# A change to a kernel

A Trainium2 kernel in raw Bass. Each change is traced through the code before it is run; then its result is given, and at the end why.

## The inputs

From the reference program:

~~~python
kernel_name = 'mk_metaformer_d1_conv_nchw256_r4_d8863b'
~~~

The reference program's inputs, by name, type and shape:

~~~text
x: float32 [16, 64, 56, 56]
L0_conv_weight: float32 [64, 64, 3, 3]
L0_conv_bias: float32 [64]
L0_ffn_W_gat: float32 [64, 16]
L0_ffn_att_src: float32 [4, 4]
L0_ffn_att_dst: float32 [4, 4]
L0_ffn_b_gat: float32 [16]
L0_ffn_ln_gamma: float32 [16]
L0_ffn_ln_beta: float32 [16]
L0_ffn_W1: float32 [4, 64, 128]
L0_ffn_b1: float32 [4, 128]
L0_ffn_W2: float32 [4, 128, 64]
L0_ffn_b2: float32 [4, 64]
L0_ffn_edge_index: int32 [2, 262144]
~~~

## The kernel

This version passes the check below. Parts that the changes do not touch are left out, as marked.

~~~python
from contextlib import ExitStack, contextmanager
import concourse.bass as bass
from concourse import mybir
F32 = mybir.dt.float32
BF16 = mybir.dt.bfloat16
F16 = mybir.dt.float16
I32 = mybir.dt.int32
U32 = mybir.dt.uint32
U16 = mybir.dt.uint16
ALU = mybir.AluOpType
ACT = mybir.ActivationFunctionType
AX = mybir.AxisListType
P = 128
B, CH, HGT, WID = 16, 64, 56, 56
# ... lines 15 to 20 left out
M = B * HGT * WID
TOK = 112
TOK_TILES = HALF // TOK
GROUP = 36
FLAT = B * CH * HGT * WID
GROUPS_P = -(-FLAT // (GROUP * P))
QCHUNKS = 17
QGROUPS = GROUPS_P // QCHUNKS
FLAT_P = GROUPS_P * GROUP
assert QCHUNKS * QGROUPS == GROUPS_P
# ... lines 31 to 35 left out
ECOLS = EDGES // P
HEADS, DIM = 4, 4
FEAT = HEADS * DIM
ROW = FEAT + 2 * HEADS
VALS = FEAT + HEADS
# ... lines 41 to 44 left out
NQ = M // P
SORT_TILES = 64
SG = ECOLS // SORT_TILES
# ... lines 48 to 53 left out
U = 4
UNIT_RUN_BITS = 7
UG = 4
G = UG * U
# ... lines 58 to 64 stand in the diff
ALL_PLACES = PLACES + SG * RUN_COLS
assert 1 << RUN_BITS == RUN and 1 << UNIT_RUN_BITS == U * P // RUN == P
BLKS = NB + 1
EXPERTS, HID = 4, 128
# ... lines 69 to 77 left out
def link(eng, instr, sig):
    instr.then_inc(sig.sem, 1)
    sig.k += 1
    eng.wait_ge(sig.sem, sig.value)
def hold(eng, sem, value, turns):
    eng.wait_ge(sem, value)
    eng.sem_inc(turns, 1)
@contextmanager
def rolled(eng, start, stop, sig, per_trip):
    first = sig.value
    with eng.Fori(start, stop) as i:
        sig.base, sig.k = (i - start) * per_trip + first, 0
        yield i
        assert sig.k == per_trip, sig.k
    sig.base, sig.k = first + (stop - start) * per_trip, 0
def build(nc, x, conv_w, conv_b, w_gat, att_src, att_dst, b_gat, ln_g, ln_b, w1, b1, w2, b2, edges, out):
    ctx = ExitStack()
    with ctx:
        def sb(name, shape, dt=F32):
            return ctx.enter_context(nc.sbuf_tensor(name, shape, dt))
        def sems(names):
            return {n: ctx.enter_context(nc.semaphore(n)) for n in names.split()}
# ... lines 100 to 103 left out
        x1_d = dram("x1_d", [B * CHUNKS, P, CHUNK])
        t_d = dram("t_d", [B * CHUNKS, P, CHUNK])
        mlp_d = dram("mlp_d", [B * CHUNKS, 2, P, 2, CHUNK])
        node_d = dram("node_d", [M, ROW])
        edge_d = dram("edge_d", [P * ALL_PLACES, RUN * FIELDS], F16)
        blk_d = dram("blk_d", [P * ID_W], I32)
        gate_d = dram("gate_d", [NQ // GQ, GQ, 3 * EXPERTS, P], BF16)
# ... lines 111 to 119 left out
        eps_t = sb("eps_t", [P, 1])
        scratch_i = sb("scratch_i", [P, P], I32)
        cbias = sb("cbias", [P, 1])
        proj = sb("proj", [P, 2, ROW])
        att = sb("att", [P, 2, FEAT])
        attw = sb("attw", [P, FEAT])
        vecs = sb("vecs", [P, 3, FEAT])
# ... lines 127 to 134 left out
        with ExitStack() as ph:
            def tb(name, shape, dt=F32):
                return ph.enter_context(nc.sbuf_tensor(name, shape, dt))
# ... lines 138 to 143 left out
            X, D = [], []
# ... lines 145 to 149 left out
            dev = tb("dev", [TOK, TOK_TILES, 2])
# ... lines 151 to 214 left out
            def _(sp):
# ... lines 216 to 218 left out
                for h in range(2):
# ... lines 220 to 222 left out
                    sp.dma_start(proj[a:a + CH, h, 0:FEAT], w_gat).then_inc(s["weights_loaded"], 16)
                    sp.dma_start(w1s[a:a + CH], w1.rearrange("e d f -> d e f")).then_inc(s["weights_loaded"], 16)
                for k, v in enumerate((b_gat, ln_g, ln_b)):
                    sp.dma_start(vecs[:, k, :], v.rearrange("(k f) -> k f", k=1).broadcast_to([P, FEAT])).then_inc(s["weights_loaded"], 16)
                for k, v in enumerate((att_src, att_dst)):
                    sp.dma_start(att[:, k, :], v.rearrange("(k h) d -> k (h d)", k=1).broadcast_to([P, FEAT])).then_inc(s["weights_loaded"], 16)
# ... lines 229 to 234 left out
                def load_x(b, k):
                    for h in range(2):
                        sp.dma_start(X[k][h * CH:(h + 1) * CH].rearrange("p c n -> p (c n)"), pixels(x, b, h)).then_inc(s[f"x_loaded{k}"], 16)
# ... lines 238 to 251 left out
                for k in range(2):
                    sp.wait_ge(s[f"xn_stored{k}"], B // 2 * 32)
# ... lines 254 to 268 left out
                for k in range(2):
                    sp.wait_ge(s[f"q_stored{k}"], (QCHUNKS + 1 - k) // 2 * 16)
                def load_c(b, k):
                    for h in range(2):
# ... lines 273 to 275 left out
                        sp.dma_start(X[k][h * CH:(h + 1) * CH].rearrange("p c n -> p (c n)"), pixels(x, b, h)).then_inc(s[f"c_loaded{k}"], 16)
# ... lines 277 to 280 left out
                def store_pair(i, more):
                    for k in range(2):
                        b = i * 2 + k
                        hold(sp, s["summed"], b + 1, s["sp_turns"])
                        sp.dma_start(x1_d[bass.ds(b * CHUNKS, CHUNKS)].rearrange("c p n -> p c n"), X[k]).then_inc(s[f"x1_stored{k}"], 16)
# ... lines 286 to 288 left out
                        sp.dma_start(t_d[bass.ds(b * CHUNKS, CHUNKS)].rearrange("c p n -> p c n"), D[k]).then_inc(s[f"t_stored{k}"], 16)
# ... lines 290 to 299 left out
                for k in range(2):
                    sp.wait_ge(s[f"x1_stored{k}"], B // 2 * 16)
                    sp.wait_ge(s[f"t_stored{k}"], B // 2 * 16)
                sp.wait_ge(s["rows_stored"], B * 32)
                sp.wait_ge(s["blk_stored"], 16)
            @block.gpsimd
            def _(pool):
                step = Signal(s["pstep"])
# ... lines 308 to 354 left out
                for k in range(2):
                    pool.wait_ge(sent[k], SG // 2 * RUN_COLS * 16)
# ... lines 357 to 361 left out
            def variance_of(pe, k, done):
                squares = S[:].rearrange("p c n -> p (c n)")
                for j in range(TOK_TILES):
                    mm = pe.matmul(C[0:TOK, k, VAR_AT + j * 2:VAR_AT + (j + 1) * 2], squares[:, j * TOK:(j + 1) * TOK],
                                   halves[:].rearrange("p (h c) -> p h c", h=2)[:, :, 0], start=True, stop=True)
                mm.then_inc(done, 1)
# ... lines 368 to 374 left out
            def _(pe):
                pe.wait_ge(s["const_ready"], 1)
                pe.wait_ge(s["counted"], 1)
                n = NB * SG // 4
# ... lines 379 to 387 left out
                def sort_step(g, k, j):
                    if j == 0 and not (isinstance(g, int) and g < 2):
                        pe.wait_ge(s["group_out"], g - 1)
                    pe.wait_ge(s["spread_steps"], g * 2 + j + 1)
                    fields = wide_rec[:, j].rearrange("p v c t -> p (v c) t")
                    for t in range(STEP):
                        mm = pe.matmul(C[:, k, 0:FIELDS * SLOT_COLS], hot_lo[:, j, :, t], fields[:, :, t],
                                       start=(j == 0 and t == 0), stop=(j == 1 and t == STEP - 1))
                    mm.then_inc(s["step_sums"], 1)
                def norm_pair(i):
                    for k in range(2):
# ... lines 399 to 402 left out
                        mean_of(pe, X[k], s["mean_ready"])
                        pe.wait_ge(s["squared"], b + 1)
                        variance_of(pe, k, s["var_ready"])
# ... lines 406 to 408 left out
                with pe.Fori(1, B // 2) as i:
                    norm_pair(i)
                for k in range(2):
                    for j in range(2):
                        sort_step(k, k, j)
                with pe.Fori(1, SG // 4) as i:
# ... lines 415 to 420 stand in the diff
                        for t in range(TAPS):
                            r0 = c * CHUNK_ROWS + t // 3
                            mm = pe.matmul(A[:, c, 0:CHUNK], cw_t[:, t, :], Q[k][:, r0:r0 + CHUNK_ROWS, t % 3:t % 3 + WID],
                                           start=(t == 0), stop=(t == TAPS - 1))
                    mm.then_inc(s["conv_done"], 1)
                def project(b, k):
                    if not (isinstance(b, int) and b == 0):
                        pe.wait_ge(s["rows_ready"], b)
                    tokens = D[k].rearrange("p c n -> p (c n)")
                    for j in range(TOK_TILES):
                        mm = pe.matmul(C[0:TOK, 2 + j // 7, (j % 7) * 2 * ROW:(j % 7 + 1) * 2 * ROW],
                                       tokens[:, j * TOK:(j + 1) * TOK], proj[:].rearrange("p s f -> p (s f)"), start=True, stop=True)
# ... lines 433 to 452 stand in the diff
                    image_pair(i)
                image_pair(B // 2 - 1, True)
                project(B - 1, 1)
            @block.scalar
            def _(act):
# ... lines 458 to 460 left out
                def group_out(i, k):
                    act.wait_ge(s["step_sums"], i * 4 + k * 2 + 2)
                    if not (isinstance(i, int) and i == 0):
                        act.wait_ge(sent[k], i * (RUN_COLS * 16))
                    act.copy(run_slots[:, k].rearrange("p c v -> p v c"),
                             C[:, k, 0:FIELDS * SLOT_COLS].rearrange("p (v c) -> p v c", v=FIELDS)).then_inc(s["group_out"], 1)
                def deviations(eps, k, ready):
                    act.activation(dev[:].rearrange("p j h -> p (j h)"), C[0:TOK, k, VAR_AT:VAR_AT + 2 * TOK_TILES], ACT.Sqrt, bias=eps[0:TOK]).then_inc(ready, 1)
                with act.Fori(0, B // 2) as i:
                    for k in range(2):
# ... lines 471 to 473 left out
                        deviations(eps_c, k, s["deviated"])
                for k in range(2):
                    group_out(0, k)
# ... lines 477 to 488 stand in the diff
                        act.activation(S[:], D[k], ACT.Square).then_inc(s["squared2"], 1)
# ... lines 490 to 500 stand in the diff
                step = Signal(s["vstep"])
                def L(instr):
                    link(dve, instr, step)
                dve.wait_ge(s["edges_loaded"], 32)
                field_i = run[:].bitcast(I32)
                L(dve.tensor_scalar(field_i, dst[:], BLK_BITS, None, ALU.arith_shift_right))
                L(dve.tensor_copy(blk_h[:], field_i))
                by_group = mask_h[:].rearrange("p (g t) -> p g t", g=SG)
                for b in range(NB):
                    L(dve.tensor_scalar(mask_h[:], blk_h[:], float(b), None, ALU.is_equal))
                    for n in (SORT_TILES // 2, SORT_TILES // 4):
                        L(dve.tensor_tensor(by_group[:, :, 0:n], by_group[:, :, 0:n], by_group[:, :, n:2 * n], ALU.add))
                    L(dve.tensor_reduce(count[:, b, :], by_group[:, :, 0:SORT_TILES // 4], AX.X, ALU.add))
                dve.engine_nop().then_inc(s["counted"], 1)
                by_step = field_i.rearrange("p (n t) -> p n t", t=STEP)
                rest_i = pos[:].bitcast(I32)
# ... lines 517 to 522 left out
                L(dve.scalar_tensor_tensor(out=rec[:, :, 1, :], in0=by_step, scalar=float(P), in1=rest_i.rearrange("p (n t) -> p n t", t=STEP), op0=ALU.add, op1=ALU.add))
# ... lines 524 to 526 left out
                n = NB * SG // 4
                runs_i = field_i[:, 0:NB * SG]
                dve.wait_ge(s["const_ready"], 1)
                dve.wait_ge(s["prefix_ready"], 1)
                L(dve.tensor_scalar(banks(runs_i), C[:, :, 0:n], float(RUN - 1), None, ALU.add))
                L(dve.tensor_scalar(runs_i, runs_i, RUN_BITS, None, ALU.arith_shift_right))
                L(dve.tensor_copy(flat_runs, runs_i))
                L(dve.tensor_tensor_scan(flat_before, flat_runs, zeros_h[:], 0.0, ALU.add, ALU.add))
                L(dve.tensor_tensor(flat_before, flat_before, flat_runs, ALU.subtract))
                L(dve.tensor_reduce(start_b[:], runs, AX.X, ALU.add))
                L(dve.tensor_scalar(units_i[:], start_b[:], float(P - 1), None, ALU.add))
                L(dve.tensor_scalar(units_i[:], units_i[:], UNIT_RUN_BITS, None, ALU.arith_shift_right))
                L(dve.tensor_copy(units_b[:], units_i[:]))
                L(dve.tensor_tensor_scan(end_b[:], units_b[:], zero_row[:, 0:NB], 0.0, ALU.add, ALU.add))
                L(dve.tensor_tensor(start_b[:], end_b[:], units_b[:], ALU.subtract))
                L(dve.tensor_scalar(start_b[:], start_b[:], float(P), None, ALU.mult))
                L(dve.tensor_tensor(passed[:], end_b[:].rearrange("p (k n) -> p k n", k=1).broadcast_to([P, ID_W, NB]),
                                    unit_no[:].rearrange("p (n k) -> p n k", k=1).broadcast_to([P, ID_W, NB]), ALU.is_le))
                L(dve.tensor_reduce(unit_blk[:], passed[:], AX.X, ALU.add))
                L(dve.tensor_scalar(unit_blk_i[:], unit_blk[:], float(NB - 1), float(HI), ALU.min, ALU.mult))
                dve.engine_nop().then_inc(s["blocks_ready"], 1)
                L(dve.tensor_tensor(start_b[:], start_b[:], before[:, :, 0], ALU.subtract))
                L(dve.tensor_tensor(shift_g[:, :, 0:NB].rearrange("p g b -> p b g"), before,
                                    start_b[:].rearrange("p (b k) -> p b k", k=1).broadcast_to([P, NB, SG]), ALU.add))
                L(dve.tensor_scalar(shift_g[:, :, NB], lane[:, 0:SG], float(P * RUN_COLS), float(P * PLACES), ALU.mult, ALU.add))
                L(dve.tensor_copy(runs_g[:, :, 0:NB], runs.rearrange("p b g -> p g b")))
                L(dve.memset(runs_g[:, :, NB:BLKS], 0.0))
                L(dve.tensor_tensor_scan(local[:].rearrange("p g b -> p (g b)"), keep[:].rearrange("p g b -> p (g b)"),
                                         runs_g.rearrange("p g b -> p (g b)"), 0.0, ALU.mult, ALU.add))
# ... lines 556 to 559 left out
                L(dve.tensor_scalar(before, local[:, :, 0:NB].rearrange("p g b -> p b g"), float(RUN), -1.0, ALU.mult, ALU.add))
# ... lines 561 to 571 left out
                def one_hot_step(i, k, j):
                    g = i * 2 + k
                    if not (isinstance(g, int) and g == 0):
                        dve.wait_ge(s["step_sums"], g * 2 + j - 1)
                    cols = bass.ds((g * 2 + j) * STEP, STEP)
                    def over(v, n):
                        return v.rearrange("p (k t) -> p k t", k=1).broadcast_to([P, n, STEP])
                    L(dve.tensor_tensor(hot_lo[:, j], lane_h[:], over(slot_lo[:, cols], P), ALU.is_equal))
                    L(dve.tensor_tensor(hot_col, lane_h[:, 0:SLOT_COLS, :], over(slot_col[:, cols], SLOT_COLS), ALU.is_equal))
                def spread_step(i, k, j):
                    dve.tensor_tensor(wide_rec[:, j], hot_col.rearrange("p (k c) t -> p k c t", k=1).broadcast_to([P, FIELDS, SLOT_COLS, STEP]),
                                      rec[:, bass.ds(i * 4 + k * 2 + j, 1), :, :].rearrange("p k v t -> p v k t").broadcast_to([P, FIELDS, SLOT_COLS, STEP]),
                                      ALU.mult).then_inc(s["spread_steps"], 1)
                def group_places(i, k):
                    here = bass.ds(i * 2 + k, 1)
                    L(dve.tensor_tensor(reached[:], local[:, here, :].broadcast_to([P, RUN_COLS, BLKS]),
                                        run_no[:].rearrange("p (c k) -> p c k", k=1).broadcast_to([P, RUN_COLS, BLKS]), ALU.is_le))
                    L(dve.tensor_tensor(reached[:], reached[:], delta[:, here, :].broadcast_to([P, RUN_COLS, BLKS]), ALU.mult))
                    L(dve.tensor_reduce(place[:], reached[:], AX.X, ALU.add))
                    L(dve.tensor_tensor(place_i[:], place[:], run_no[:], ALU.add))
                    L(dve.tensor_scalar(place_p[:], place_i[:], P - 1, None, ALU.bitwise_and))
                    L(dve.tensor_scalar(place_i[:], place_i[:], LO_BITS, None, ALU.arith_shift_right))
                    if not (isinstance(i, int) and i == 0):
                        dve.wait_ge(sent[k], i * (RUN_COLS * 16))
                    dve.scalar_tensor_tensor(out=slots[:, k, :].bitcast(I32), in0=place_p[:], scalar=float(ALL_PLACES), in1=place_i[:],
                                             op0=ALU.mult, op1=ALU.add).then_inc(s["group_slots"], 1)
                SORT_LINKS = 2 * 2 + 6
                def quantise(vals, whole, quant, n):
# ... lines 600 to 605 left out
                    L(dve.tensor_scalar(ginv[:, 0:n], ginv[:, 0:n], 128.0, None, ALU.mult))
                    L(dve.tensor_scalar(gscale[:, 0:n], gscale[:, 0:n], 1.0 / 128.0, None, ALU.mult))
                    L(dve.tensor_tensor(vals, vals, wide(ginv[:, 0:n]), ALU.mult))
                    L(dve.tensor_scalar(vals, vals, MAGIC, MAGIC + 127.0, ALU.add, ALU.min))
                    L(dve.tensor_scalar(whole, vals, MAGIC - 128.0, MAGIC, ALU.max, ALU.subtract))
                    return dve.tensor_tensor(quant, whole, wide(gscale[:, 0:n]), ALU.mult)
# ... lines 612 to 620 left out
                for h in range(2):
                    a = slice(h * CH, (h + 1) * CH)
                    for k in range(2):
                        L(dve.tensor_tensor(attw[a, :], proj[a, h, 0:FEAT], att[a, k, :], ALU.mult))
                        L(dve.tensor_reduce(proj[a, h, FEAT + k * HEADS:FEAT + (k + 1) * HEADS],
                                            attw[a, :].rearrange("p (h d) -> p h d", h=HEADS), AX.X, ALU.add))
# ... lines 627 to 630 left out
                per_image = NB // B
                def scale(t, done):
                    flat, split = t.rearrange("p c n -> p (c n)"), 3 * 4 * TOK
                    L(dve.tensor_tensor(flat[:, 0:split].rearrange("p (k n) -> p k n", k=3), flat[:, 0:split].rearrange("p (k n) -> p k n", k=3),
                                        A[:, 0:3, 0:4 * TOK], ALU.mult))
                    dve.tensor_tensor(flat[:, split:HALF], flat[:, split:HALF], A[:, 3, 0:HALF - split], ALU.mult).then_inc(done, 1)
                def norm_pair(i):
                    for k in range(2):
# ... lines 639 to 642 left out
                        dve.tensor_tensor(D[k], X[k], A[:, :, 0:CHUNK], ALU.subtract).then_inc(s["centred"], 1)
                        rank(b * per_image)
                        dve.wait_ge(s["deviated"], b + 1)
                        dve.reciprocal(rstd[:], dev[:]).then_inc(s["rstd_ready"], 1)
# ... lines 647 to 652 left out
                with rolled(dve, 1, B // 2, step, 2 * (1 + per_image * 4)) as i:
                    norm_pair(i)
                for r in range(B * per_image, NB):
# ... lines 656 to 661 left out
                L(dve.tensor_scalar(slot_i, slot_i, RUN - 1, None, ALU.bitwise_and))
                L(dve.scalar_tensor_tensor(out=slot_col, in0=rest_i, scalar=float(RUN), in1=slot_i, op0=ALU.mult, op1=ALU.add))
                def quantise_chunk(i, k):
                    dve.wait_ge(s[f"f_loaded{k}"], i * 16 + 16)
# ... lines 666 to 704 stand in the diff
            nodes = tb("nodes", [P, NQ, ROW])
            acc = tb("acc", [P, NQ, VALS])
            srt = tb("srt", [P, TILES, FIELDS], F16)
            lo = srt[:, :, 2]
            hi = tb("hi", [P, TILES], BF16)
            src_no = tb("src_no", [P, TILES], I32)
            blk_row = tb("blk_row", [1, P * ID_W], I32)
            amax = tb("amax", [P, HEADS])
            amax_t = tb("amax_t", [HEADS, 1])
            amax_d = tb("amax_d", [HEADS, HEADS])
            na = tb("na", [P, NQ, HEADS])
            nb = tb("nb", [P, NQ, HEADS])
            lo_hot = tb("lo_hot", [P, UNROLL, G, P])
            hi_hot = tb("hi_hot", [P, UNROLL, G, HI])
            lo_hot_t = tb("lo_hot_t", [P, G, P])
            dst_rows = tb("dst_rows", [P, 2, UG, HI, HEADS])
            gath = tb("gath", [P, BUFS, G, ROW])
            places = tb("places", [P, BUFS, G], U32)
            picked = tb("picked", [P, G, HEADS, HI])
            adst = tb("adst", [P, G, HEADS])
            shift = tb("shift", [P, G, HEADS])
            logit = tb("logit", [P, G, HEADS])
            weight = tb("weight", [P, G, HEADS])
            vals = tb("vals", [P, G, VALS])
            spread = tb("spread", [P, G, HI, VALS])
# ... lines 730 to 733 left out
            s = sems(
                "nodes_loaded sorted_loaded src_ready vstep2 amax_rows amax_turned amax_diag amax_spread self_logits self_weights "
                "lo_hot_ready dst_rows_ready turned turned_copied picked_ready picked_read logits_ready weights_ready rows_used "
                "spread_ready scattered places_ready pool_turns2 sp_turns2 act_turns2 "
                "t_loaded0 t_loaded1 t_used0 t_used1 hidden gelu_ready pair_done pair_out "
                "squares_ready sqvar_ready sqrt_ready exp_in exp_ready gates_split gates_turned gates_copied gates_stored"
            )
            mlp_stored = [ctx.enter_context(nc.semaphore(f"mlp_stored{h}")) for h in range(2)]
            gathered = [ctx.enter_context(nc.semaphore(f"gathered{k}")) for k in range(BUFS)]
            gate_stored = [ctx.enter_context(nc.semaphore(f"gate_stored{k}")) for k in range(GATE_BUFS)]
            block = ph.enter_context(nc.Block())
            parts = nodes[:].rearrange("p q f -> p (q f)")[:, 0:NQ * 3 * EXPERTS // 2].bitcast(BF16).rearrange("p (q e) -> p q e", e=3 * EXPERTS)
            def over_nodes(v, n):
                return v.rearrange("p (k f) -> p k f", k=1).broadcast_to([P, NQ, n])
            def bank_of(u):
                return 1 + u // 2, u % 2 * HI * VALS
            def unit_blocks(eng, g):
                return nc.values_load_multi_w_load_instructions(
                    blk_row[0:1, bass.ds(g * UG, UG)], engines=[eng.engine], min_val=0, max_val=NQ - HI,
# ... lines 753 to 760 stand in the diff
                sp.dma_start(blk_row[:], blk_d.rearrange("(k n) -> k n", k=1)).then_inc(s["sorted_loaded"], 16)
                for k in range(4):
                    n = NQ // 4
                    sp.dma_start(nodes[:, k * n:(k + 1) * n, :], node_d.rearrange("(q l) f -> l q f", l=P)[:, k * n:(k + 1) * n, :]).then_inc(s["nodes_loaded"], 16)
                for h in range(2):
                    sp.dma_start(T[h * CH:(h + 1) * CH], t_d[0, h * CH:(h + 1) * CH]).then_inc(s[f"t_loaded{h}"], 16)
                with sp.Fori(1, MLP_CHUNKS) as m:
# ... lines 768 to 770 left out
                for k in range(NQ // GQ):
                    sp.wait_ge(s["gates_copied"], k + 1)
                    sp.dma_start(gate_d[k].rearrange("q e l -> (q e) l"), gate_rows[:, k % GATE_BUFS, :]).then_inc(gate_stored[k % GATE_BUFS], 16)
                for k in range(GATE_BUFS):
                    sp.wait_ge(gate_stored[k], 16 * len(range(k, NQ // GQ, GATE_BUFS)))
            @block.gpsimd
# ... lines 777 to 795 stand in the diff
                act.activation(nb[:], nb[:], ACT.Exp).then_inc(s["self_weights"], 1)
                def turned_copy(g, half):
                    act.wait_ge(s["turned"], g * 2 + half + 1)
                    if not (isinstance(g, int) and g == 0):
                        act.wait_ge(s["picked_ready"], g * 2 - 1 + half)
                    for c in range(2):
                        t = half * G // 2 + c * 4
# ... lines 803 to 819 left out
                def stage_dst(g, k):
                    if not (isinstance(g, int) and g < 2):
                        act.wait_ge(s["picked_ready"], g * 2 - 2)
                        act.sem_inc(s["act_turns2"], 1)
                    qs = unit_blocks(act, g)
                    for v in range(UG):
                        act.copy(dst_rows[:, k % 2, v], nodes[:, bass.ds(qs[v], HI), FEAT + HEADS:ROW]).then_inc(s["dst_rows_ready"], 1)
# ... lines 827 to 833 stand in the diff
                        stage_dst(g + 3, k + 3)
                    if with_mlp:
                        gelu(m, h, 1)
                        pair_out(m, h, 0)
                        gelu(m, h, 2)
                    if left >= 2:
# ... lines 840 to 842 left out
                    if left >= 1:
                        weigh(g + 1)
                    if left >= 2:
# ... lines 846 to 857 left out
                for k in range(UNROLL):
                    body(0, k, True)
                with act.Fori(1, MLP_TRIPS) as i:
                    for k in range(UNROLL):
                        body(i, k, True)
# ... lines 863 to 869 stand in the diff
                act.wait_ge(s["squares_ready"], 1)
                act.activation(acc[:, :, 0:FEAT], nodes[:, :, 0:FEAT], ACT.Square).then_inc(s["sqvar_ready"], 1)
                act.wait_ge(s["squares_ready"], 2)
                act.activation(na[:, :, 1], na[:, :, 0], ACT.Sqrt, bias=eps_t[:], scale=1.0 / FEAT).then_inc(s["sqrt_ready"], 1)
                act.wait_ge(s["exp_in"], 1)
                act.activation(nb[:], nb[:], ACT.Exp).then_inc(s["exp_ready"], 1)
            @block.tensor
            def _(pe):
                pe.wait_ge(s["amax_rows"], 1)
                pe.transpose(C[0:HEADS, 1, 0:P], amax[:], ident[:]).then_inc(s["amax_turned"], 1)
                pe.wait_ge(s["amax_diag"], 1)
                pe.matmul(A[:, 3, 0:HEADS], ones[0:HEADS, :], amax_d[:], start=True, stop=True).then_inc(s["amax_spread"], 1)
                def turn(g, k, half):
# ... lines 883 to 886 left out
                    for j in range(G // 2):
                        mm = pe.transpose(A[:, j // 4, (j % 4) * P:(j % 4 + 1) * P], lo_hot[:, k, half * G // 2 + j, :], ident[:])
                    mm.then_inc(s["turned"], 1)
                def pick_dst(g, k, half):
# ... lines 891 to 893 left out
                    pe.wait_ge(s["dst_rows_ready"], g * UG + (half + 1) * UG // 2)
                    for t in range(half * G // 2, (half + 1) * G // 2):
                        mm = pe.matmul(C[:, 0, t * HI * HEADS:(t + 1) * HI * HEADS], lo_hot_t[:, t, :],
                                       dst_rows[:, k % 2, t // U].rearrange("p h f -> p (h f)"), start=True, stop=True)
                    mm.then_inc(s["picked_ready"], 1)
                def scatter(g, k, units):
                    if units[0] == 0:
                        pe.wait_ge(s["spread_ready"], g + 1)
                    for u in units:
                        bank, at = bank_of(u)
                        for j in range(U):
                            mm = pe.matmul(C[:, bank, at:at + HI * VALS], lo_hot[:, k, u * U + j, :],
# ... lines 906 to 921 left out
                    a = slice(e % 2 * CH, (e % 2 + 1) * CH)
                    mm = pe.matmul(A[a, 3, 0:CHUNK], w2s[:, e, :], hid[:], start=True, stop=True)
                    if e % 2:
                        mm.then_inc(s["pair_done"], 1)
# ... lines 926 to 932 stand in the diff
                                down(m, h, e - 1)
                            if e < EXPERTS:
                                up(m, h, e)
                    mlp_step(0)
                    scatter(g, k, range(0, 2))
                    mlp_step(1)
                    scatter(g, k, range(2, UG))
                    mlp_step(2)
                    if turns:
                        turn(g + 2, k2, 0)
                    mlp_step(3)
                    if turns:
# ... lines 945 to 947 left out
                    if turns:
# ... lines 949 to 955 left out
                for k in range(UNROLL):
                    body(0, k, True)
                with pe.Fori(1, MLP_TRIPS) as i:
                    for k in range(UNROLL):
                        body(i, k, True)
# ... lines 961 to 967 stand in the diff
                        pe.wait_ge(s["gates_split"], 1)
                    if k >= 4:
                        pe.wait_ge(s["gates_copied"], k - 3)
                    pe.transpose(A[0:GQ * 3 * EXPERTS, k % 4, 0:P // 2].bitcast(BF16), parts[:, k * GQ:(k + 1) * GQ, :].rearrange("p q e -> p (q e)"), ident_h[:]).then_inc(s["gates_turned"], 1)
            @block.vector
            def _(dve):
                step = Signal(s["vstep2"])
                def L(instr):
                    link(dve, instr, step)
                dve.wait_ge(s["sorted_loaded"], 32)
                mixed_i = spread[:].rearrange("p t h v -> p (t h v)").bitcast(I32)[:, 0:TILES]
                L(dve.tensor_copy(mixed_i, srt[:, :, 1]))
                L(dve.tensor_scalar(src_no[:], mixed_i, P - 1, None, ALU.bitwise_and))
                dve.scalar_tensor_tensor(out=src_no[:], in0=srt[:, :, 0], scalar=float(P), in1=src_no[:], op0=ALU.mult, op1=ALU.add).then_inc(s["src_ready"], 1)
                L(dve.tensor_scalar(mixed_i, mixed_i, LO_BITS, None, ALU.arith_shift_right))
                L(dve.tensor_copy(hi[:], mixed_i))
                def one_hots(g, k):
                    L(dve.tensor_tensor(hi_hot[:, k], lane[:, 1:HI + 1].rearrange("p (k h) -> p k h", k=1).broadcast_to([P, G, HI]),
                                        hi[:, bass.ds(g * G, G)].rearrange("p (t k) -> p t k", k=1).broadcast_to([P, G, HI]), ALU.is_equal))
                    dve.tensor_tensor(lo_hot[:, k], lane[:].rearrange("p (k h) -> p k h", k=1).broadcast_to([P, G, P]),
                                      lo[:, bass.ds(g * G, G)].rearrange("p (t k) -> p t k", k=1).broadcast_to([P, G, P]),
# ... lines 989 to 992 left out
                a_src, a_dst = nodes[:, :, FEAT:FEAT + HEADS], nodes[:, :, FEAT + HEADS:ROW]
                dve.tensor_reduce(amax[:], a_src.rearrange("p q f -> p f q"), AX.X, ALU.max).then_inc(s["amax_rows"], 1)
                dve.wait_ge(s["amax_turned"], 1)
                L(dve.tensor_reduce(amax_t[:], C[0:HEADS, 1, 0:P], AX.X, ALU.max))
                dve.tensor_scalar(amax_d[:], ident[0:HEADS, 0:HEADS], amax_t[:], None, ALU.mult).then_inc(s["amax_diag"], 1)
                dve.wait_ge(s["amax_spread"], 1)
                L(dve.tensor_copy(amax[:], A[:, 3, 0:HEADS]))
                def leaky(out_t, v):
                    return dve.scalar_tensor_tensor(out=out_t, in0=v, scalar=0.2, in1=v, op0=ALU.mult, op1=ALU.max)
                L(dve.tensor_tensor(na[:], a_dst, over_nodes(amax[:], HEADS), ALU.add))
                L(leaky(na[:], na[:]))
                L(dve.tensor_tensor(nb[:], a_src, a_dst, ALU.add))
                L(leaky(nb[:], nb[:]))
                dve.tensor_tensor(nb[:], nb[:], na[:], ALU.subtract).then_inc(s["self_logits"], 1)
                dve.wait_ge(s["self_weights"], 1)
                L(dve.tensor_copy(acc[:, :, FEAT:VALS], nb[:]))
                for h in range(HEADS):
                    L(dve.tensor_tensor(acc[:, :, h * DIM:(h + 1) * DIM], nodes[:, :, h * DIM:(h + 1) * DIM],
                                        nb[:, :, h:h + 1].broadcast_to([P, NQ, DIM]), ALU.mult))
                def per_edge(v):
                    return v.rearrange("p (k f) -> p k f", k=1).broadcast_to([P, G, HEADS])
                def logits(g, i, k):
                    dve.wait_ge(s["picked_ready"], g * 2 + 2)
                    dve.tensor_tensor(picked[:], C[:, 0, 0:G * HI * HEADS].rearrange("p (t h f) -> p t f h", t=G, h=HI),
                                      hi_hot[:, k].rearrange("p t (k h) -> p t k h", k=1).broadcast_to([P, G, HEADS, HI]),
                                      ALU.mult).then_inc(s["picked_read"], 1)
                    dve.wait_ge(s["picked_read"], g + 1)
                    L(dve.tensor_reduce(adst[:], picked[:], AX.X, ALU.add))
                    L(dve.tensor_tensor(shift[:], adst[:], per_edge(amax[:]), ALU.add))
                    L(leaky(shift[:], shift[:]))
                    dve.wait_ge(gathered[k % BUFS], (i * (UNROLL // BUFS) + k // BUFS + 1) * (G * 16))
                    L(dve.tensor_tensor(adst[:], adst[:], gath[:, k % BUFS, :, FEAT:FEAT + HEADS], ALU.add))
                    L(leaky(adst[:], adst[:]))
                    dve.tensor_tensor(logit[:], adst[:], shift[:], ALU.subtract).then_inc(s["logits_ready"], 1)
                def add_up(g):
                    qs = unit_blocks(dve, g)
                    for u in range(UG):
                        bank, at = bank_of(u)
                        if u % 2 == 0:
                            dve.wait_ge(s["scattered"], g * 2 + bank)
                        here = acc[:, bass.ds(qs[u], HI), :]
                        L(dve.tensor_tensor(here, here, C[:, bank, at:at + HI * VALS].rearrange("p (h v) -> p h v", h=HI), ALU.add))
                def spread_out(g, k):
                    dve.wait_ge(s["weights_ready"], g + 1)
                    L(dve.tensor_copy(vals[:, :, FEAT:VALS], weight[:]))
                    h4 = vals[:, :, 0:FEAT].rearrange("p t (h d) -> p t h d", h=HEADS)
                    dve.tensor_tensor(h4, gath[:, k % BUFS, :, 0:FEAT].rearrange("p t (h d) -> p t h d", h=HEADS),
                                      weight[:].rearrange("p t (h k) -> p t h k", k=1).broadcast_to([P, G, HEADS, DIM]),
                                      ALU.mult).then_inc(s["rows_used"], 1)
                    dve.wait_ge(s["rows_used"], g + 1)
                    dve.tensor_tensor(spread[:], hi_hot[:, k].rearrange("p t (h k) -> p t h k", k=1).broadcast_to([P, G, HI, VALS]),
                                      vals[:].rearrange("p t (k v) -> p t k v", k=1).broadcast_to([P, G, HI, VALS]),
# ... lines 1045 to 1051 stand in the diff
                    if left >= 1:
                        logits(g + 1, i + (k + 1) // UNROLL, (k + 1) % UNROLL)
                    add_up(g)
                logits(0, 0, 0)
# ... lines 1056 to 1062 stand in the diff
                L(dve.reciprocal(nb[:], na[:]))
                dev = nodes[:, :, 0:FEAT]
                for h in range(HEADS):
                    L(dve.tensor_tensor(dev[:, :, h * DIM:(h + 1) * DIM], agg[:, :, h * DIM:(h + 1) * DIM],
                                        nb[:, :, h:h + 1].broadcast_to([P, NQ, DIM]), ALU.mult))
                L(dve.tensor_tensor(dev, dev, over_nodes(vecs[:, 0, :], FEAT), ALU.add))
# ... lines 1069 to 1080 stand in the diff
                L(dve.tensor_scalar(na[:], nb[:], 1.0 / HEADS, None, ALU.mult))
                rank, beat = acc[:, :, 0:EXPERTS], acc[:, :, EXPERTS]
                for e in range(EXPERTS):
                    L(dve.memset(rank[:, :, e], float(EXPERTS - 1 - e)))
                for e in range(EXPERTS):
                    for f in range(e + 1, EXPERTS):
                        L(dve.tensor_tensor(beat, na[:, :, e], na[:, :, f], ALU.is_ge))
                        L(dve.tensor_tensor(rank[:, :, e], rank[:, :, e], beat, ALU.subtract))
                        L(dve.tensor_tensor(rank[:, :, f], rank[:, :, f], beat, ALU.add))
                top, total = acc[:, :, EXPERTS], acc[:, :, EXPERTS + 1]
                L(dve.tensor_reduce(top, na[:], AX.X, ALU.max))
                dve.tensor_tensor(nb[:], na[:], acc[:, :, EXPERTS:EXPERTS + 1].broadcast_to([P, NQ, EXPERTS]), ALU.subtract).then_inc(s["exp_in"], 1)
                dve.wait_ge(s["exp_ready"], 1)
                L(dve.tensor_scalar(rank, rank, 1.5, None, ALU.is_lt))
                L(dve.tensor_tensor(nb[:], nb[:], rank, ALU.mult))
                L(dve.tensor_reduce(total, nb[:], AX.X, ALU.add))
                L(dve.reciprocal(top, total))
                L(dve.tensor_tensor(nb[:], nb[:], acc[:, :, EXPERTS:EXPERTS + 1].broadcast_to([P, NQ, EXPERTS]), ALU.mult))
                for r in range(3):
                    part = parts[:, :, r * EXPERTS:(r + 1) * EXPERTS]
                    if r < 2:
                        L(dve.tensor_copy(part, nb[:]))
                        L(dve.tensor_tensor(nb[:], nb[:], part, ALU.subtract))
                    else:
                        dve.tensor_copy(part, nb[:]).then_inc(s["gates_split"], 1)
                for k in range(NQ // GQ):
# ... lines 1107 to 1110 left out
        with ExitStack() as ph:
            def tb(name, shape, dt=F32):
                return ph.enter_context(nc.sbuf_tensor(name, shape, dt))
# ... lines 1114 to 1122 left out
            ROUNDS = B // 4
# ... lines 1124 to 1127 left out
            def _(sp):
# ... lines 1129 to 1131 left out
                def load_gates(pair, half):
                    sp.dma_start(gate_t[:, half], gate_d.rearrange("k q e l -> e (k q) l")[:, bass.ds(pair * PAIR_Q, PAIR_Q), :]).then_inc(s[f"gate_loaded{half}"], 16)
# ... lines 1134 to 1187 left out
            def _(dve):
                def add_x1(r, t):
                    dve.wait_ge(s["folded"], (r * STEPS + t + 1) * 4)
                    dve.tensor_tensor(X1[:, t % NBUF], X1[:, t % NBUF], C[:, t % 2, 0:CHUNK], ALU.add).then_inc(s["summed3"], 1)
                def round_of(r, first):
                    for t in range(STEPS):
                        dve.wait_ge(chunk_in[t % NBUF], (r * (STEPS // NBUF) + t // NBUF + 1) * 32)
                        for h in range(2):
                            for j in range(2):
# ... lines 1197 to 1200 left out
                                dve.tensor_tensor(gated[:, w % 4, :], mlp[:, t % NBUF, h, j, :], A[:, w % 4, 0:CHUNK], ALU.mult).then_inc(s["gated_ready"], 1)
# ... lines 1202 to 1223 left out
~~~

## The check

Each version is built for the chip and then run in the instruction-level simulator with its race detector on. The run must end, and the outputs must be finite and agree with the reference within bounds. A version can fail by a data race, a semaphore race, a deadlock, NaN or inf, wrong values, a read of memory that it has not written, or a refusal by the build. The simulator fills memory that was never written with NaN and refuses most reads of bytes that still belong to an earlier tile.

## Change 1, to the kernel above

~~~diff
--- before.py
+++ after.py
@@ -58,7 +58,7 @@
 BUFS = 4
 UNROLL = 4
 MAX_UNITS = (EDGES + SG * NB * (RUN - 1) + NB * (U * P - RUN)) // (U * P)
-NG = -(-MAX_UNITS // (UG * UNROLL)) * UNROLL
+NG = -(-MAX_UNITS // UG)
 TILES = NG * G
 ID_W = -(-NG * UG // P)
 PLACES = TILES // RUN
@@ -415,6 +415,8 @@
                     for k in range(2):
                         for j in range(2):
                             sort_step(i * 2 + k, k, j)
+                for j in range(2):
+                    sort_step(SG // 2, 0, j)
                 def convolve(i, k):
                     pe.wait_ge(s[f"c_loaded{k}"], i * 64 + 64)
                     for c in range(CHUNKS):
@@ -433,20 +435,21 @@
                     mm.then_inc(s["projected"], 1)
                 def image_pair(i, last=False):
                     for k in range(2):
-                        b, g = i * 2 + k, i * 2 + k + SG // 2
+                        b, g = i * 2 + k, i * 2 + k + SG // 2 + 1
                         pe.wait_ge(s["summed"], b + 1)
                         mean_of(pe, X[k], s["mean2_ready"])
                         if not (isinstance(b, int) and b == 0):
                             project(b - 1, 1 - k)
                         pe.wait_ge(s["squared2"], b + 1)
-                        variance_of(pe, 1 - k, s["var2_ready"])
-                        sort_step(g, k, 0)
+                        variance_of(pe, k, s["var2_ready"])
+                        if not (last and k == 1):
+                            sort_step(g, 1 - k, 0)
                         pe.wait_ge(s["rstd2_ready"], b + 1)
                         spread_rstd(pe, s["rstd2_spread"])
                         pe.wait_ge(s["tokens_ready"], b + 1)
                         if not (last and k == 1):
                             convolve(i + k, 1 - k)
-                        sort_step(g, k, 1)
+                            sort_step(g, 1 - k, 1)
                 convolve(0, 0)
                 image_pair(0)
                 with pe.Fori(1, B // 2 - 1) as i:
@@ -477,12 +480,13 @@
                 with act.Fori(1, SG // 4) as i:
                     for k in range(2):
                         group_out(i, k)
+                group_out(SG // 4, 0)
                 def rows_out(b):
                     act.wait_ge(s["projected"], b + 1)
                     if not (isinstance(b, int) and b == 0):
                         act.wait_ge(s["rows_stored"], b * 32)
                     act.copy(rows[:].rearrange("p (k j) f -> p k (j f)", k=2), C[0:TOK, 2:4, 0:14 * ROW]).then_inc(s["rows_ready"], 1)
-                def image_pair(i):
+                def image_pair(i, last=False):
                     for k in range(2):
                         b = i * 2 + k
                         act.wait_ge(s["centred2"], b + 1)
@@ -490,11 +494,13 @@
                         if not (isinstance(b, int) and b == 0):
                             rows_out(b - 1)
                         act.wait_ge(s["var2_ready"], b + 1)
-                        deviations(eps_t, 1 - k, s["deviated2"])
-                        group_out(i + SG // 4, k)
+                        deviations(eps_t, k, s["deviated2"])
+                        if not (last and k == 1):
+                            group_out(i + SG // 4 + k, 1 - k)
                 image_pair(0)
-                with act.Fori(1, B // 2) as i:
+                with act.Fori(1, B // 2 - 1) as i:
                     image_pair(i)
+                image_pair(B // 2 - 1, True)
                 rows_out(B - 1)
             @block.vector
             def _(dve):
@@ -666,39 +672,46 @@
                     if not (isinstance(i, int) and i == 0):
                         dve.wait_ge(s[f"q_stored{k}"], i * 16)
                     quantise(F[k], Fq[k], Fq[k], QGROUPS).then_inc(s["quantised"], 1)
-                def quantise_and_sort(i):
-                    for k in range(2):
-                        quantise_chunk(i, k)
-                        for j in range(2):
-                            one_hot_step(i, k, j)
-                            spread_step(i, k, j)
-                        group_places(i, k)
-                quantise_and_sort(0)
-                with rolled(dve, 1, SG // 4, step, 2 * (9 + SORT_LINKS)) as i:
-                    quantise_and_sort(i)
-                quantise_chunk(QCHUNKS // 2, 0)
-                def image_pair(i):
-                    for k in range(2):
-                        b = i * 2 + k
-                        one_hot_step(i + SG // 4, k, 0)
+                def quantise_and_sort(i, k):
+                    quantise_chunk(i, k)
+                    for j in range(2):
+                        one_hot_step(i, k, j)
+                        spread_step(i, k, j)
+                    group_places(i, k)
+                for k in range(2):
+                    quantise_and_sort(0, k)
+                with rolled(dve, 1, QCHUNKS // 2, step, 2 * (9 + SORT_LINKS)) as i:
+                    for k in range(2):
+                        quantise_and_sort(i, k)
+                quantise_and_sort(QCHUNKS // 2, 0)
+                def image_pair(i, last=False):
+                    for k in range(2):
+                        b, at = i * 2 + k, (i + SG // 4 + k, 1 - k)
+                        sorts = not (last and k == 1)
+                        if sorts:
+                            one_hot_step(*at, 0)
                         dve.wait_ge(s["conv_done"], b + 1)
                         dve.scalar_tensor_tensor(out=X[k], in0=A[:, :, 0:CHUNK], scalar=cbias[:], in1=X[k],
                                                  op0=ALU.add, op1=ALU.add).then_inc(s["summed"], 1)
-                        spread_step(i + SG // 4, k, 0)
+                        if sorts:
+                            spread_step(*at, 0)
                         dve.wait_ge(s["mean2_ready"], b + 1)
                         if not (isinstance(i, int) and i == 0):
                             dve.wait_ge(s[f"t_stored{k}"], i * 16)
                         dve.tensor_tensor(D[k], X[k], A[:, :, 0:CHUNK], ALU.subtract).then_inc(s["centred2"], 1)
-                        group_places(i + SG // 4, k)
+                        if sorts:
+                            group_places(*at)
                         dve.wait_ge(s["deviated2"], b + 1)
                         dve.reciprocal(rstd[:], dev[:]).then_inc(s["rstd2_ready"], 1)
-                        one_hot_step(i + SG // 4, k, 1)
-                        spread_step(i + SG // 4, k, 1)
+                        if sorts:
+                            one_hot_step(*at, 1)
+                            spread_step(*at, 1)
                         dve.wait_ge(s["rstd2_spread"], b + 1)
                         scale(D[k], s["tokens_ready"])
                 image_pair(0)
-                with rolled(dve, 1, B // 2, step, 2 * (1 + SORT_LINKS)) as i:
+                with rolled(dve, 1, B // 2 - 1, step, 2 * (1 + SORT_LINKS)) as i:
                     image_pair(i)
+                image_pair(B // 2 - 1, True)
         with ExitStack() as ph:
             def tb(name, shape, dt=F32):
                 return ph.enter_context(nc.sbuf_tensor(name, shape, dt))
@@ -753,8 +766,9 @@
                     skip_runtime_bounds_check_because="the blocks are clamped to the last one where they are made")[1]
             MLP_CHUNKS = B * CHUNKS
             MLP_TRIPS = MLP_CHUNKS * 2 // UNROLL
-            TRIPS = NG // UNROLL
-            assert MLP_TRIPS < TRIPS
+            TRIPS = -(-NG // UNROLL)
+            LAST = NG - (TRIPS - 1) * UNROLL
+            assert MLP_TRIPS < TRIPS and UG == 4 and LAST >= 3
             @block.sync
             def _(sp):
                 sp.dma_start(srt[:].rearrange("p c k -> p (c k)"), edge_d.rearrange("(p n) e -> p (n e)", p=P)[:, 0:TILES * FIELDS]).then_inc(s["sorted_loaded"], 16)
@@ -777,19 +791,23 @@
             def _(pool):
                 step = Signal(s["places_ready"])
                 pool.wait_ge(s["src_ready"], 1)
-                def gather(i, k):
+                def gather(i, k, n):
                     if not (isinstance(i, int) and i == 0):
-                        pool.wait_ge(s["rows_used"], (i - 1) * BUFS + k + 1)
-                    link(pool, pool.tensor_copy(places[:, k, :].bitcast(I32), src_no[:, bass.ds((i * BUFS + k) * G, G)]), step)
+                        pool.wait_ge(s["rows_used"], (i - 1) * BUFS + k + n)
+                    link(pool, pool.tensor_copy(places[:, k:k + n, :].bitcast(I32).rearrange("p n t -> p (n t)"),
+                                                src_no[:, bass.ds((i * BUFS + k) * G, n * G)]), step)
                     pool.sem_inc(s["pool_turns2"], 1)
-                    for j in range(G):
-                        pool.indirect_dma_start(gath[:, k, j, :], None, node_d,
-                                                bass.IndirectOffsetOnAxis(ap=places[:, k, j:j + 1], axis=0)).then_inc(gathered[k], 16)
-                for k in range(BUFS):
-                    gather(0, k)
-                with rolled(pool, 1, NG // BUFS, step, BUFS) as i:
-                    for k in range(BUFS):
-                        gather(i, k)
+                    for b in range(k, k + n):
+                        for j in range(G):
+                            pool.indirect_dma_start(gath[:, b, j, :], None, node_d,
+                                                    bass.IndirectOffsetOnAxis(ap=places[:, b, j:j + 1], axis=0)).then_inc(gathered[b], 16)
+                for k in range(0, BUFS, 2):
+                    gather(0, k, 2)
+                with rolled(pool, 1, NG // BUFS, step, BUFS // 2) as i:
+                    for k in range(0, BUFS, 2):
+                        gather(i, k, 2)
+                for k in range(0, NG % BUFS, 2):
+                    gather(NG // BUFS, k, min(2, NG % BUFS - k))
             @block.scalar
             def _(act):
                 act.wait_ge(s["self_logits"], 1)
@@ -827,7 +845,7 @@
                 def body(i, k, with_mlp, last=False):
                     g = i * UNROLL + k
                     m, h = i * (UNROLL // 2) + k // 2, k % 2
-                    left = UNROLL - 1 - k if last else UNROLL
+                    left = LAST - 1 - k if last else UNROLL
                     if with_mlp:
                         gelu(m, h, 0)
                     if left >= 3:
@@ -863,7 +881,7 @@
                 with act.Fori(MLP_TRIPS, TRIPS - 1) as i:
                     for k in range(UNROLL):
                         body(i, k, False)
-                for k in range(UNROLL):
+                for k in range(LAST):
                     body(TRIPS - 1, k, False, True)
                 for h in range(2):
                     act.wait_ge(mlp_stored[h], MLP_CHUNKS * 16)
@@ -926,7 +944,7 @@
                 def body(i, k, with_mlp, last=False):
                     g, k2 = i * UNROLL + k, (k + 2) % UNROLL
                     m, h = i * (UNROLL // 2) + k // 2, k % 2
-                    turns = not last or k + 2 < UNROLL
+                    turns = not last or k + 2 < LAST
                     def mlp_step(e):
                         if with_mlp:
                             if e:
@@ -961,7 +979,7 @@
                 with pe.Fori(MLP_TRIPS, TRIPS - 1) as i:
                     for k in range(UNROLL):
                         body(i, k, False)
-                for k in range(UNROLL):
+                for k in range(LAST):
                     body(TRIPS - 1, k, False, True)
                 for k in range(NQ // GQ):
                     if k == 0:
@@ -1045,7 +1063,7 @@
                                       ALU.mult).then_inc(s["spread_ready"], 1)
                 def body(i, k, last=False):
                     g = i * UNROLL + k
-                    left = UNROLL - 1 - k if last else UNROLL
+                    left = LAST - 1 - k if last else UNROLL
                     spread_out(g, k)
                     if left >= 2:
                         one_hots(g + 2, (k + 2) % UNROLL)
@@ -1056,7 +1074,7 @@
                 with rolled(dve, 0, TRIPS - 1, step, UNROLL * (5 + UG + 2)) as i:
                     for k in range(UNROLL):
                         body(i, k)
-                for k in range(UNROLL):
+                for k in range(LAST):
                     body(TRIPS - 1, k, True)
                 agg, den = acc[:, :, 0:FEAT], acc[:, :, FEAT:VALS]
                 L(dve.tensor_scalar(na[:], den, 1e-16, None, ALU.add))
@@ -1069,12 +1087,13 @@
                 L(dve.tensor_reduce(na[:, :, 0], dev, AX.X, ALU.add))
                 L(dve.tensor_scalar(na[:, :, 1], na[:, :, 0], 1.0 / FEAT, None, ALU.mult))
                 dve.tensor_tensor(dev, dev, na[:, :, 1:2].broadcast_to([P, NQ, FEAT]), ALU.subtract).then_inc(s["squares_ready"], 1)
+                scaled = lo_hot[:].rearrange("p b t l -> p (b t l)")[:, 0:NQ * FEAT].rearrange("p (q f) -> p q f", q=NQ)
+                L(dve.tensor_tensor(scaled, dev, over_nodes(vecs[:, 1, :], FEAT), ALU.mult))
                 dve.wait_ge(s["sqvar_ready"], 1)
                 dve.tensor_reduce(na[:, :, 0], agg, AX.X, ALU.add).then_inc(s["squares_ready"], 1)
+                L(dve.tensor_reduce(nb[:], scaled.rearrange("p q (h d) -> p q d h", h=HEADS), AX.X, ALU.add))
                 dve.wait_ge(s["sqrt_ready"], 1)
                 L(dve.reciprocal(na[:, :, 2], na[:, :, 1]))
-                L(dve.tensor_tensor(dev, dev, over_nodes(vecs[:, 1, :], FEAT), ALU.mult))
-                L(dve.tensor_reduce(nb[:], dev.rearrange("p q (h d) -> p q d h", h=HEADS), AX.X, ALU.add))
                 L(dve.tensor_tensor(nb[:], nb[:], na[:, :, 2:3].broadcast_to([P, NQ, EXPERTS]), ALU.mult))
                 L(dve.tensor_reduce(amax[:], vecs[:, 2, :].rearrange("p (h d) -> p d h", h=HEADS), AX.X, ALU.add))
                 L(dve.tensor_tensor(nb[:], nb[:], over_nodes(amax[:], EXPERTS), ALU.add))
~~~

### Trace

1. Hunks in order.
- `NG` rounds to `UG` only; `TILES`, `ID_W`, `PLACES` follow.
- PE gains `sort_step(SG // 2, 0, j)` after the first sort loop (bank `C[:, 0]`, `group_out`, `spread_steps`, `step_sums`).
- PE `image_pair`: `g` up by 1, sort in bank `1 - k`, variance in bank `k`, no sort on the last image.
- ACT: extra `group_out(SG // 4, 0)`; `deviations` in bank `k`; `group_out(i + SG // 4 + k, 1 - k)`; last pair peeled.
- DVE: one more `quantise_and_sort`; `at`; last pair peeled.
- `TRIPS`, `LAST`, the assert.
- Pool `gather` takes two buffers at once (`places`, `gath`, `rows_used`, `gathered`), with a tail.
- ACT, PE, DVE last trips use `LAST`.
- DVE epilogue: `scaled` over `lo_hot`, `nb` reduce moved earlier.

2. Sizes. The old loops sort `SG // 2` groups, then 16 more, one per image, and Pool waits for `SG // 2 * RUN_COLS * 16` per parity, so SG = 32. `SG // 4` = 8 = `QCHUNKS // 2`. ECOLS = 2048, EDGES = 262144, NQ = 392. `per_image = NB // B` with leftovers gives NB above 16. `U * P // RUN == P` gives RUN = 4. The lines defining NB and HI are left out. With NB = 49 (HI = 8): MAX_UNITS = (262144 + 4704 + 24892) // 512 = 569, NG = 143 against the old 144, TRIPS = 36, LAST = 3, ID_W = 5. `G * HI * HEADS` = 512 fills bank 0 and two `HI * VALS` blocks of 160 fit a bank, which agrees with HI = 8. The assert holds: 32 < 36, 3 >= 3. NG * UG = 572 >= 569 covers all units.

3. Do the three engines agree on group and bank? PE: image b sorts g = b + 17 in bank 1 - k. DVE and ACT: (i + 8 + k, 1 - k) gives 2i + 17 for k = 0 and 2(i + 9) = b + 17 for k = 1. b = 0: g = 17, bank 1. b = 14: g = 31, bank 1. b = 15: none. Groups 0 to 16 come before, so 32 in all, and the bank equals g's parity. The Pool send lines are left out; its totals of 16 per parity stand. `group_out` waits `step_sums` >= 2g + 2: 34 for g = 16, 64 for g = 31, the PE total. `sent[k]` waits use the same i as g // 2.

4. Does `variance_of(pe, k)` collide with ACT reading bank k? At b = 0 it writes bank 0, last read by `group_out(8, 0)` for group 16. ACT runs that copy before the Square that increments `squared2`, and PE waits `squared2` >= 1 first. At b = 1, bank 1 is read by `group_out` of group 17 at the end of ACT's image 0, again before the Square. The Trainium skill (PSUM — Partial Sum Buffer) states that ScalarE's queue is strict FIFO and that engine-attached updates fire on completion, so the Square's increment follows the copy on one in-order pipe. The bank relation (variance in the bank of the previous group) is that of the old code with parity shifted.

5. Does `sort_step(g, 1 - k, 0)` overwrite bank 1 - k too soon? Earlier readers are `group_out` of g - 2, closed by `pe.wait_ge(s["group_out"], g - 1)`, and `deviations` of image b - 1, closed by the chain `deviated2`, `rstd2_ready`, which PE waited on in image b - 1. `start=True` of the variance clears bits only in bank k, where no group is open. For the added g = 16 steps the wait is `group_out` >= 15, after group 14's copy out of bank 0.

6. Deadlock in phase one? PE's group 16 steps need `spread_steps` 33 and 34; DVE issues them after `quantise_chunk(8, 0)`, which precedes `convolve(0, 0)` by way of `q_stored`. `one_hot_step(8, 0, 0)` waits `step_sums` >= 31, `(8, 0, 1)` waits 32; both come from group 15. In image 0, `one_hot_step` for g = 17 waits 33, given before the convolution; j = 1 waits 34. In image b, j = 1 waits 2g, from the previous image's last sort step. DVE's `group_places` for g = 18 waits `sent[0]` >= 9 groups, which needs group 16 out: ACT does it before image 0. On the last image `convolve` and both sorts are skipped together; at b = 14 both run. No cycle appears.

7. Link counts. `2 * (9 + SORT_LINKS)` per trip over 1..7 is unchanged. The image loop runs 1..6 with `2 * (1 + SORT_LINKS)`; the peeled pair runs outside `rolled`, with `sig.base` restored. On image 15 the removed blocks carried waits on `step_sums` and `sent` only; the remaining ops each keep `conv_done`, `mean2_ready`, `deviated2`, `rstd2_spread`. `scale` follows a PE wait.

8. Pool gather. `gather(1, 0, 2)` fills groups 4 and 5 and waits `rows_used` >= 2, so groups 0 and 1 are consumed; `gather(1, 2, 2)` waits 4. `rows_used` g + 1 follows DVE's wait on `gathered`, so the DMAs that read `places` have landed before the copy rewrites it. Tail with NG = 143: `gather(35, 0, 2)` waits 138, `gather(35, 2, 1)` waits 139, reading `src_no` up to 143 * 16 = TILES. Can DVE starve? `logits(4)` sits in body 3 and needs `rows_used` 2 from body 1; `logits(6)` in body 5 needs 4 from body 3. Always ahead. `gathered[b]` waits (i + 1) * 256; is a later gather in flight then? Groups g + 4 into buffer b need `rows_used` past g, which follows that wait. Links per trip: 2 = `BUFS // 2`. The slice `places[:, k:k + n, :]` is contiguous.

9. Last trip, LAST = 3: groups 140, 141, 142. DVE `left` = 2, 1, 0: `one_hots(142)` at k = 0, `logits` to 142. In trip 34 `one_hots` reaches 141. PE turns 142 at k = 0 only. ACT `stage_dst(g + 3)` reaches 142 in trip 34 (g = 139) and is skipped in the last trip. No index passes 142. The prologues are left out and cover low groups only.

10. `scaled` over `lo_hot`: 392 * 16 = 6272 of 8192 floats, in bounds. Is PE still reading `lo_hot`? `add_up(142)` waits `scattered` >= 2g + 2 at u = 2, the last scatter; the last turn was earlier on PE, and the Trainium skill (TensorE: Matmul & The Clock Gate) states matmuls complete in program order. DVE's own `lo_hot` writes are long consumed.

11. The new multiply reads `dev` directly after the subtract that writes it, which carries `.then_inc(s["squares_ready"], 1)` and no `L`. In the old code `dve.wait_ge(s["sqvar_ready"], 1)` came next, and ACT's Square waited `squares_ready` 1, so the read was ordered through ACT. Now `L(dve.tensor_tensor(scaled, dev, ...))` stands before that wait; `link` waits after the instruction, not before. Nothing orders the write of `dev` against this read. The Trainium skill (VectorE: DVE Perf Modes) states that the drain does not make a same-engine read-after-write safe. The fault is present on every schedule.

12. Remainder. The `nb` reduce follows a linked `scaled` write; its neighbour writes `na[:, :, 0]`, disjoint. `nb`'s earlier readers are linked. `dev` is no longer rewritten, and `parts` is written much later. The arithmetic is unchanged.

13. Weighing. The sort reshuffle, gather pairing and shortened last trip show no fault in the printed waits. The unguarded read of `dev` in step 11 is certain and comes before any value check. The forecast is a data race on `nodes[:, :, 0:FEAT]` between two consecutive VectorE instructions; a refusal through `LAST >= 3` is possible only if NB differs from step 2.

Verdict before the run: it fails with a data race (chance of passing: 6 in 100).

### Result

The version failed with a data race.

~~~text
RaceCondition: Single-core race (core 0)
READ(nodes) without proper synchronization with prior op WRITE(nodes) which is DVE instruction #3513, but this READ is only synchronized with DVE instructions through #3512.
Prior Instruction I-7980 : DVE TensorTensor wait:S[vstep2]>=1597 out=[dt.float32@nodes_set:[[9408, 128], [24, 392], [1, 16]]] in=[dt.float32@nodes_set:[[9408, 128], [24, 392], [1, 16]], dt.float32@na_set+1:[[1568, 128], [4, 392], [0, 16]]] op=AluOpType.subtract  update:S[squares_ready]++1
Current Instruction I-7981 : DVE TensorTensor out=[dt.float32@lo_hot_set:[[8192, 128], [1, 6272]]] in=[dt.float32@nodes_set:[[9408, 128], [24, 392], [1, 16]], dt.float32@vecs_set+16:[[48, 128], [0, 392], [1, 16]]] op=AluOpType.mult  update:S[vstep2]++1
~~~

## Trying a fix

Step 11 found this fault: I-7980, DVE #3513, is the subtract whose only increment is `squares_ready`; I-7981 is the `scaled` multiply, ordered only through #3512. A repair must make DVE wait for `squares_ready` 1 before that multiply, which keeps it ahead of the `sqvar_ready` wait.

~~~diff
--- before.py
+++ after.py
@@ -1089,4 +1089,5 @@
                 dve.tensor_tensor(dev, dev, na[:, :, 1:2].broadcast_to([P, NQ, FEAT]), ALU.subtract).then_inc(s["squares_ready"], 1)
                 scaled = lo_hot[:].rearrange("p b t l -> p (b t l)")[:, 0:NQ * FEAT].rearrange("p (q f) -> p q f", q=NQ)
+                dve.wait_ge(s["squares_ready"], 1)
                 L(dve.tensor_tensor(scaled, dev, over_nodes(vecs[:, 1, :], FEAT), ALU.mult))
                 dve.wait_ge(s["sqvar_ready"], 1)
~~~

The wait passes only when the subtract has completed, so the multiply reads finished values in `nodes`. The second increment of `squares_ready` comes later on DVE, after the wait, and ACT's waits for 1 and 2 keep their meaning; no link count changes. The later `nb` reduce follows the linked multiply. What remains is a fault hidden behind this one, in the value check or in left-out lines, which weighs little. Chance of passing: 88 in 100.

The patched version passed the check.

The run confirms that the wait ends the race and that no other fault of the change shows in the simulator; the patched version was not run on a chip. The patch cures the fault: the increment belongs to the subtract itself. It gives up only the start of the multiply before the subtract completes; the multiply can still overlap ScalarE's Square. The wait is not the only repair, as "must" above suggests: moving the multiply below the `sqvar_ready` wait would also order it, without that overlap.

## Why change 1 failed

The rule comes from the Trainium skill (VectorE: DVE Perf Modes): the drain does not make a same-engine read-after-write safe, and a semaphore does. In the passing kernel the next line was `dve.wait_ge(s["sqvar_ready"], 1)`, and ScalarE's Square had waited for the subtract before raising that count. That page measured stale reads on trn2 for a `[P, 1]` scalar operand and for the tail of a just-written tile; this multiply reads the whole tile from its start, and whether it would read stale data on a chip was not run.

The trace in hindsight. Step 11 decided it: it named both instructions, the old ordering through `sqvar_ready`, and that `link` waits afterwards. One printed statement is false: step 7 says the blocks removed on image 15 carried waits on `step_sums` and `sent` only, but their ten `L` calls also waited on `vstep`; the passing run shows that their removal made no fault in the simulator. Step 2 rested on a guess for NB = 49 and HI = 8; its results recount (569, 143, 36, 3), and the build's acceptance settles the doubt about `LAST >= 3`. Steps 3 and 9 rested on left-out Pool send lines and prologues. Step 4 took completion order from ScalarE's FIFO queue, further than the page goes. The pass of the patched version bears out the conclusions of steps 3 to 10 and 12 for the simulator, not for the chip. The trace named no second fault, and the runs showed none.

To carry over. When a VectorE read is moved ahead of a wait on another engine's semaphore, check whether that wait was what ordered it after an unlinked VectorE write of the same bytes. An increment on the writer does not order the read until the reading engine waits on it, directly or through a chain.
